# A change to a kernel

A Trainium2 kernel in raw Bass for eight cores. Each change is traced through the code before it is run; then its result is given, and at the end why.

## The inputs

From the reference program:

~~~python
kernel_name = 'mk_sandwich_d1_jaxref_2048_db4f90'
def setup_inputs(seed: int = 0):
    np.random.seed(seed)
    _w = jnp.asarray
    def _L0_attn_setup():
        import jax, jax.numpy as jnp
        import numpy as np
        N_HEADS = 32
        N_KV_HEADS = 8
        ROPE_THETA = 10000.0
        def _rope(x):
            B, S, H, D = x.shape
            inv_freq = 1.0 / ROPE_THETA ** (jnp.arange(0, D, 2, dtype=jnp.float32) / D)
            ang = jnp.arange(S, dtype=jnp.float32)[:, None] * inv_freq[None, :]
            cos = jnp.cos(ang)[None, :, None, :].astype(x.dtype)
            sin = jnp.sin(ang)[None, :, None, :].astype(x.dtype)
            x1 = x[..., 0::2]
            x2 = x[..., 1::2]
            r1 = x1 * cos - x2 * sin
            r2 = x1 * sin + x2 * cos
            return jnp.stack([r1, r2], axis=-1).reshape(B, S, H, D)
        key = jax.random.key(seed)
        ks = jax.random.split(key, 5)
        dim, kv_dim = (2048, 512)
        B, S = (2, 1024)
        s = 0.02
        return {'x': jax.random.normal(ks[0], (B, S, dim), dtype=jnp.float32), 'wq': jax.random.normal(ks[1], (dim, dim), dtype=jnp.float32) * s, 'wk': jax.random.normal(ks[2], (dim, kv_dim), dtype=jnp.float32) * s, 'wv': jax.random.normal(ks[3], (dim, kv_dim), dtype=jnp.float32) * s, 'wo': jax.random.normal(ks[4], (dim, dim), dtype=jnp.float32) * s}
    _L0_attn_in = _L0_attn_setup()
    def _L0_ffn_setup():
        import jax, jax.numpy as jnp
        import numpy as np
        @jax.custom_vjp
        def ste_sign(x):
            return jnp.sign(x)
        def _ste_fwd(x):
            return (jnp.sign(x), None)
        def _ste_bwd(_, g):
            return (g,)
        ste_sign.defvjp(_ste_fwd, _ste_bwd)
        D_MODEL = 2048
        D_HIDDEN = 8192
        key = jax.random.key(seed)
        k_x, k_up, k_dn = jax.random.split(key, 3)
        x = jax.random.normal(k_x, (2, 2048, D_MODEL), dtype=jnp.float32)
        up_weight = jax.random.normal(k_up, (D_HIDDEN, D_MODEL), dtype=jnp.float32) * 0.02
        down_weight = jax.random.normal(k_dn, (D_MODEL, D_HIDDEN), dtype=jnp.float32) * 0.02
        up_scale = jnp.ones((D_HIDDEN,), dtype=jnp.float32)
        down_scale = jnp.ones((D_MODEL,), dtype=jnp.float32)
        output_scale = jnp.ones((1,), dtype=jnp.float32)
        return {'x': x, 'up_weight': up_weight, 'down_weight': down_weight, 'up_scale': up_scale, 'down_scale': down_scale, 'output_scale': output_scale}
    _L0_ffn_in = _L0_ffn_setup()
    _d = {
        "L0_attn_x": _L0_attn_in["x"],
        "L0_attn_wq": _L0_attn_in["wq"],
        "L0_attn_wk": _L0_attn_in["wk"],
        "L0_attn_wv": _L0_attn_in["wv"],
        "L0_attn_wo": _L0_attn_in["wo"],
        "L0_ffn_up_weight": _L0_ffn_in["up_weight"],
        "L0_ffn_down_weight": _L0_ffn_in["down_weight"],
        "L0_ffn_up_scale": _L0_ffn_in["up_scale"],
        "L0_ffn_down_scale": _L0_ffn_in["down_scale"],
        "L0_ffn_output_scale": _L0_ffn_in["output_scale"],
    }
    _x0 = _d["L0_attn_x"]
    _d["L0_attn_x"] = jax.random.normal(jax.random.fold_in(jax.random.key(seed), 1), (2, 4096, 2048), dtype=_x0.dtype)
    del _x0
    return _d
~~~

## The kernel

This version passes the check below. Parts that the changes do not touch are left out, as marked.

~~~python
import numpy as np
from contextlib import ExitStack
import concourse.bass as bass
import concourse.mybir as mybir
from concourse.bass_utils import run_bass_kernel_spmd
F32 = mybir.dt.float32
BF16 = mybir.dt.bfloat16
AF = mybir.ActivationFunctionType
ALU = mybir.AluOpType
ENGINES = ("sync", "gpsimd", "tensor", "vector", "scalar")
KB = 1024
NT = 32
class Prog:
    def __init__(self, nc, block, stack):
        self.nc = nc
        self.block = block
        self.stack = stack
        self.buf = {e: [] for e in ENGINES}
        self.cnt = {}
        self.sems = {}
        self.seen = {e: {} for e in ENGINES}
    def sem(self, name):
        self.sems[name] = self.stack.enter_context(self.nc.semaphore(name))
        self.cnt[name] = 0
    def do(self, eng, fn, sig=None, inc=1):
        if sig is None:
            self.buf[eng].append(("op", fn, None, 0))
            return None
        self.cnt[sig] += inc
        self.buf[eng].append(("op", fn, sig, inc))
        return (sig, self.cnt[sig])
    def wait(self, eng, *toks):
        for tok in toks:
            if tok is None:
                continue
            sig, val = tok
            if val <= 0 or self.seen[eng].get(sig, 0) >= val:
                continue
            self.seen[eng][sig] = val
            self.buf[eng].append(("wait", sig, val))
    def now(self, sig):
        return (sig, self.cnt[sig])
    def v(self, fn):
        return self.do("vector", fn, "v")
    def s(self, fn):
        return self.do("scalar", fn, "s")
    def mm(self, out, lhsT, rhs, start, stop, sig=False):
        return self.do("tensor", lambda e: e.matmul(out, lhsT, rhs, start=start, stop=stop),
                       "t" if sig else None)
    def tr(self, out, in_, ident, sig=False):
        return self.do("tensor", lambda e: e.transpose(out, in_, ident), "t" if sig else None)
    def dma(self, eng, out, in_, sig):
        return self.do(eng, lambda e: e.dma_start(out=out, in_=in_), sig, 16)
    def flush(self):
# ... lines 55 to 70 left out
def build_nc():
    nc = bass.Bass("TRN2", target_bir_lowering=False)
    x = nc.dram_tensor("x", [4096, 2048], F32, kind="ExternalInput")
    wq = nc.dram_tensor("wq", [4 * 128, 8192], F32, kind="ExternalInput")
    wkv = nc.dram_tensor("wkv", [2 * 128, 8192], F32, kind="ExternalInput")
    wo = nc.dram_tensor("wo", [4 * 128, 8192], F32, kind="ExternalInput")
    upw = nc.dram_tensor("upw", [2048, 8192], F32, kind="ExternalInput")
    dnw = nc.dram_tensor("dnw", [2048, 8192], F32, kind="ExternalInput")
    ups = nc.dram_tensor("ups", [128, 64], F32, kind="ExternalInput")
    dns = nc.dram_tensor("dns", [1, 2048], F32, kind="ExternalInput")
    outsc = nc.dram_tensor("outsc", [1, 1], F32, kind="ExternalInput")
    csn = nc.dram_tensor("csn", [4096, 96], F32, kind="ExternalInput")
    ident = nc.dram_tensor("ident", [128, 128], F32, kind="ExternalInput")
    out = nc.dram_tensor("out", [1024, 2048], F32, kind="ExternalOutput")
    xr2sp = nc.dram_tensor("xr2sp", [1024, 2048], F32, kind="Internal")
    xsp = nc.dram_tensor("xsp", [24 * 128, 2048], BF16, kind="Internal")
    base = ((nc.sbuf_base + 63) // 64) * 64
    def at(name, kb, cols, dt, parts=128):
        return nc.alloc_sbuf_tensor_at(name, [parts, cols], dt, offset=base + int(kb * KB))
    stack = ExitStack()
    with stack, nc.Block() as block:
        p = Prog(nc, block, stack)
        for s in ("t", "v", "s", "x0", "x1", "x2", "x3", "cs0", "cs1", "cs2", "cs3", "cso", "c0", "c1", "g", "idl", "wql",
                  "wa0", "wa1", "wa2", "wa3", "wb0", "wb1", "wb2", "wb3", "wf0", "wf1", "wf2", "wf3",
                  "wp1", "wp2", "wp3", "sg0", "sg1", "sg2", "sg3",
                  "xr0", "xr1", "xr2", "xr3", "sp0", "sp1", "sp2", "so", "xs0", "xs1", "xs2", "rl0", "rl1",
                  "cf0", "cf1", "cf2", "cf3"):
            p.sem(s)
# ... lines 99 to 102 left out
        outs_sb = at("outs_sb", 0.625, 1, F32)
        bst = [at(f"bst{i}", 0.6875 + 0.125 * i, 24, F32) for i in range(2)]
        mv = [at(f"mv{i}", 0.9375 + 0.0625 * i, 8, F32) for i in range(2)]
        cs_own = at("cs_own", 1.0625, 8 * 96, F32)
        Z = 4.125
        KT = at("KT", Z, 4 * 4096, BF16)
        VT = at("VT", Z + 32, 4 * 32 * 192, BF16)
        xnT_own = at("xnT_own", Z + 80, 16 * 1024, BF16)
        aoT = [at(f"aoT{i}", Z + 128 + 16 * i, 16 * 512, BF16) for i in range(2)]
        QT = [[at(f"QT{h}{i}", Z + 160 + 8 * h + 4 * i, 4 * 512, BF16) for i in range(2)] for h in range(2)]
        wstg = [at(f"wstg{i}", Z + kb, 2048, F32) for i, kb in enumerate((184, 68, 160, 168))]
        wkv0 = at("wkv0", Z + 112, 16 * 512, BF16)
        wq0 = [at(f"wq0_{i}", Z + 128 + 16 * i, 16 * 512, BF16) for i in range(2)]
        xb = [at(f"xb{i}", Z + kb, 2048, F32) for i, kb in enumerate((16, 24, 184, 68))]
        xn = [at(f"xn{i}", Z + 176 + 4 * i, 2048, BF16) for i in range(2)]
        xnT_rg = [at(f"xnT_rg{i}", Z + 56 + 4 * i, 2048, BF16) for i in range(3)]
        rpS = [at(f"rpS{i}", Z + 192 + 2 * i, 512, F32) for i in range(2)]
        kS = [at(f"kS{i}", Z + 196 + 0.5 * i, 256, BF16) for i in range(2)]
        qS = [at(f"qS{i}", Z + 197 + i, 512, BF16) for i in range(2)]
        cs_rg = [at(f"cs_rg{i}", Z + 199 + 0.375 * i, 96, F32) for i in range(4)]
        wqA = at("wqA", Z + 112, 16 * 512, BF16)
        W2 = at("W2", Z + 176, 16 * 512, BF16)
        xnT_rl = [at(f"xnT_rl{i}", Z + 136 + 4 * i, 2048, BF16) for i in range(2)]
        rpF = [at(f"rpF{i}", Z + 152 + i, 256, F32) for i in range(2)]
        kvF = at("kvF", Z + 154, 512, F32)
        kqF = at("kqF", Z + 156, 1024, BF16)
        cs_f = [at(f"cs_f{i}", Z + 158 + 0.375 * i, 96, F32) for i in range(4)]
        NE = 4
        ex = [at(f"ex{i}", Z + 192 + 2 * i, 1024, BF16) for i in range(NE)]
        nsA = at("nsA", Z + 200, 512, F32)
        den = at("den", Z + 202, 256, F32)
        wo0 = at("wo0", Z + 80, 16 * 512, BF16)
        xn2T = [at("xn2Ta", Z + 96, 16 * 512, BF16), at("xn2Tb", Z + 32, 16 * 512, BF16)]
        yF = [at(f"yF{i}", Z + 112 + 8 * i, 2048, F32) for i in range(2)]
        xn2F = at("xn2F", Z + 160, 2048, BF16)
# ... lines 138 to 153 left out
        tpP = [ps0.enter_context(nc.psum_tensor(f"tpP{i}", [128, 1024], BF16)) for i in range(2)]
        kvP = [ps0.enter_context(nc.psum_tensor(f"kvP{i}", [128, 512], F32)) for i in range(2)]
        qP = [ps0.enter_context(nc.psum_tensor(f"qP{i}", [128, 512], F32)) for i in range(2)]
        ktP = ps0.enter_context(nc.psum_tensor("ktP", [128, 512], BF16))
        qtP = ps0.enter_context(nc.psum_tensor("qtP", [128, 512], BF16))
        t_eb = p.v(lambda e: e.memset(ebias[:], -20.0))
        t_eps = p.v(lambda e: e.memset(epsb[:], 1e-5))
        t_id = p.dma("gpsimd", id_bf[:], ident[:], "idl")
        t_ones = p.do("gpsimd", lambda e: e.memset(
            bass.AP(VT, 64, [[32 * 768, 128], [192, 64], [1, 64]]), 1.0), "g")
        t_x = [None] * NT
        xb_free = [None] * 4
        def load_x(t):
            if t >= NT:
                return
            p.wait("sync", xb_free[t % 4])
            t_x[t] = p.dma("sync", xb[t % 4][:], x[t * 128:(t + 1) * 128, :], "x%d" % (t % 4))
        def load_w(k):
            return p.dma("sync", wstg[k][:], wkv[0:128, k * 2048:(k + 1) * 2048], "sg%d" % k)
        def cast_w(k, t_l, eng):
            p.wait(eng, t_l)
            d = wkv0[:, k * 2048:(k + 1) * 2048]
            if eng == "scalar":
                return p.s(lambda e: e.copy(d, wstg[k][:]))
            return p.v(lambda e: e.tensor_copy(d, wstg[k][:]))
# ... lines 179 to 186 left out
        t_xn = [None] * NT
        xn_free = [None, None]
        def ln_scalars(b, t_st):
            p.wait("vector", *t_st)
            t_ag = p.v(lambda e: e.bn_aggr(mv[b][:, 0:2], bst[b][:]))
            p.wait("vector", t_ag)
            t_ng = p.v(lambda e: e.tensor_scalar(mv[b][:, 5:6], mv[b][:, 0:1], -1.0, None, ALU.mult))
            return ln_rstd(b, t_ag, t_ng)
# ... lines 195 to 205 left out
        def stats(t):
            if t >= NT:
                return
            b = t % 2
            p.wait("vector", t_x[t], bst_free[b])
            t_st = [p.v(lambda e, k=k: e.bn_stats(bst[b][:, k * 6:k * 6 + 6],
                                                  xb[t % 4][:, k * 512:(k + 1) * 512])) for k in range(4)]
            p.wait("vector", *t_st)
            t_ag[t] = p.v(lambda e: e.bn_aggr(mv[b][:, 0:2], bst[b][:]))
            p.wait("vector", t_ag[t])
            t_ng[t] = p.v(lambda e: e.tensor_scalar(mv[b][:, 5:6], mv[b][:, 0:1], -1.0, None, ALU.mult))
        def norm(t):
            if t >= NT:
                return
            b = t % 2
            ln_rstd(b, t_ag[t], t_ng[t])
            p.wait("scalar", t_x[t], xn_free[b])
            t_xn[t] = p.s(lambda e: e.activation(xn[b][:], xb[t % 4][:], AF.Identity,
                                                 bias=mv[b][:, 4:5], scale=mv[b][:, 3:4]))
            bst_free[b] = t_xn[t]
            xb_free[t % 4] = t_xn[t]
# ... lines 227 to 230 left out
        def turn(t):
            if t >= NT:
                return
            b = t % 2
            own = t < 8
            toks = []
            for h in range(2):
                p.wait("tensor", t_xn[t], tp_free[h], t_id)
                t_tp = None
                for j in range(8):
                    ic = h * 8 + j
                    t_tp = p.tr(tpP[h][:, j * 128:(j + 1) * 128], xn[b][:, ic * 128:(ic + 1) * 128],
                                id_bf[:], sig=(j == 7))
                xn_free[b] = t_tp
                if own:
                    dst = bass.AP(xnT_own, h * 8 * 1024 + t * 128, [[16 * 1024, 128], [1024, 8], [1, 128]])
                else:
                    dst = xnT_rg[t % 3][:, h * 1024:(h + 1) * 1024].rearrange("p (i c) -> p i c", c=128)
                p.wait("scalar", t_tp)
                if not own:
                    p.wait("scalar", rg_free[t % 3], t_xs[t - 3], *t_w0)
                tp_free[h] = p.s(lambda e, h=h, dst=dst: e.copy(
                    dst, tpP[h][:].rearrange("p (i c) -> p i c", c=128)))
                toks.append(tp_free[h])
            t_ev[t] = toks
        def spill(t):
            if 8 <= t < NT:
                p.wait("sync", *t_ev[t])
                t_xs[t] = p.dma("sync", xsp[(t - 8) * 128:(t - 7) * 128, :], xnT_rg[t % 3][:], "xs%d" % (t % 3))
        cs_free = [None] * 4
        rp_free = [None]
        def rope(src, n, cs, cso, dst, dst_free, rp, t_src, t_cs, at_=0):
            row = cs.shape[1]
            h = n // 64
            cosA = bass.AP(cs, cso, [[row, 128], [0, h], [1, 32], [0, 2]])
            sinA = bass.AP(cs, cso + 32, [[row, 128], [0, h], [2, 32], [1, 2]])
            col = src[1]
            swap = bass.AP(src[0], col + 1, [[512, 128], [64, h], [2, 32], [-1, 2]])
            p.wait("vector", t_src, t_cs, rp_free[0])
            p.v(lambda e: e.tensor_tensor(rp[0][:, 0:n].rearrange("p (h f q) -> p h f q", h=h, q=2),
                                          src[0][:, col:col + n].rearrange("p (h f q) -> p h f q", h=h, q=2),
                                          cosA, ALU.mult))
            t_b = p.v(lambda e: e.tensor_tensor(rp[1][:, 0:n].rearrange("p (h f q) -> p h f q", h=h, q=2),
                                                swap, sinA, ALU.mult))
            p.wait("vector", t_b, dst_free)
            rp_free[0] = p.v(lambda e: e.tensor_add(dst[:, at_:at_ + n], rp[0][:, 0:n], rp[1][:, 0:n]))
            return t_b, rp_free[0]
        def flip(src, n, dst, t_src, pool, pool_free):
            p.wait("tensor", t_src, pool_free)
            t_f = None
            for j in range(n // 128):
                t_f = p.tr(pool[:, j * 128:(j + 1) * 128], src[:, j * 128:(j + 1) * 128], id_bf[:],
                           sig=(j == n // 128 - 1))
            p.wait("vector", t_f)
            return t_f, p.v(lambda e: e.tensor_copy(dst, pool[:, 0:n].rearrange("p (j c) -> p j c", c=128)))
        def kt_dst(blk, t):
            return bass.AP(KT, blk * 8192 + t * 128, [[4 * 4096, 128], [4096, 2], [1, 128]])
        def vt_dst(blk, t):
            return bass.AP(VT, blk * 12288 + t * 192, [[32 * 768, 128], [6144, 2], [128, 2], [1, 64]])
        def qt_dst(b, t):
            return bass.AP(QT[t // 4][b % 2], (t % 4) * 128, [[4 * 512, 128], [512, 4], [1, 128]])
        t_kv = [None] * NT
        t_rk = [None] * NT
        kv_free = [[None, None], [None, None]]
        kS_free = [None, None]
# ... lines 296 to 299 left out
        def xnT_of(t, ic):
            if t < 8:
                return xnT_own[:, ic * 1024 + t * 128: ic * 1024 + t * 128 + 128]
            return xnT_rg[t % 3][:, ic * 128:(ic + 1) * 128]
        def kv_mm(t):
            b = t % 2
            p.wait("tensor", *kv_free[b])
            for ic in range(16):
                p.wait("tensor", t_ev[t][ic // 8], t_w0[ic // 4])
                t_kv[t] = p.mm(kvP[b][:], xnT_of(t, ic), wkv0[:, ic * 512:(ic + 1) * 512],
                               ic == 0, ic == 15, sig=(ic == 15))
            rg_free[t % 3] = t_kv[t]
        def kv_out(t):
            b = t % 2
            if t < 8:
                t_b, t_rk[t] = rope((kvP[b], 0), 256, cs_own, t * 96, kS[b], kS_free[b], rpS, t_kv[t], t_cso)
            else:
                t_b, t_rk[t] = rope((kvP[b], 0), 256, cs_rg[t % 4], 0, kS[b], kS_free[b], rpS, t_kv[t], t_csr[t])
                cs_free[t % 4] = t_b
            t_vt[0] = t_vt[1] = p.v(lambda e: e.tensor_copy(
                vt_dst(0, t), kvP[b][:, 256:512].rearrange("p (g a c) -> p g a c", g=2, a=2)))
            kv_free[b] = [t_b, t_vt[0]]
        def load_cs(t):
            if t < 8 or t >= NT:
                return
            p.wait("gpsimd", cs_free[t % 4])
            t_csr[t] = p.dma("gpsimd", cs_rg[t % 4][:], csn[t * 128:(t + 1) * 128, :], "cs%d" % (t % 4))
        def k_flip(t):
            kS_free[t % 2], kt_free[0] = flip(kS[t % 2], 256, kt_dst(0, t), t_rk[t], ktP, kt_free[0])
            t_kt[0] = t_kt[1] = kt_free[0]
        t_q0 = [None] * 16
        t_rq0 = [None] * 16
        q_free = [None, None]
        qS_free = [None, None]
        qt_free = [None]
        t_qt = {}
        def q0_mm(i):
            b, t = i // 8, i % 8
            p.wait("tensor", t_wq0[b], q_free[i % 2])
            for ic in range(16):
                t_q0[i] = p.mm(qP[i % 2][:], xnT_own[:, ic * 1024 + t * 128: ic * 1024 + t * 128 + 128],
                               wq0[b][:, ic * 512:(ic + 1) * 512], ic == 0, ic == 15, sig=(ic == 15))
        def q0_rope(i):
            q_free[i % 2], t_rq0[i] = rope((qP[i % 2], 0), 512, cs_own, (i % 8) * 96, qS[i % 2], qS_free[i % 2],
                                           rpS, t_q0[i], t_cso)
        def q0_flip(i):
            qS_free[i % 2], qt_free[0] = flip(qS[i % 2], 512, qt_dst(i // 8, i % 8), t_rq0[i], qtP, qt_free[0])
            t_qt[i // 8, i % 8] = qt_free[0]
        t_wq0 = [None, None]
        def load_wq0(b, after):
            p.wait("gpsimd", after)
            for k in range(4):
                t_wq0[b] = p.dma("gpsimd", wq0[b][:, k * 2048:(k + 1) * 2048],
                                 wq[b * 128:(b + 1) * 128, k * 2048:(k + 1) * 2048], "wql")
        t_w0 = [None] * 4
        stats(0)
        norm(0)
        turn(0)
        t_w0[0] = xb_free[2] = cast_w(0, l_w[0], "vector")
        load_x(2)
# ... lines 360 to 371 left out
        stats(3)
        qi = q_flipped = 0
        for t in range(NT):
            kv_mm(t)
            norm(t + 3)
            load_x(t + 7)
            turn(t + 2)
            spill(t + 2)
            if t == 1:
                load_wq0(0, t_xn[3])
                for c in range(8, 12):
                    load_cs(c)
            if t >= 1:
                k_flip(t - 1)
            if qi > q_flipped:
                q0_flip(qi - 1)
                q_flipped = qi
            kv_out(t)
            stats(t + 4)
            load_cs(t + 4 if t >= 8 else 0)
            if t == 8:
                load_wq0(1, t_kv[8])
            if t >= 8 and qi < 16 and t % 3 != 2:
                q0_mm(qi)
                q0_rope(qi)
                qi += 1
        k_flip(NT - 1)
        if qi == 16 and (1, 7) not in t_qt:
            q0_flip(15)
        p.wait("gpsimd", p.now("s"), p.now("t"), p.now("xs0"), p.now("xs1"), p.now("xs2"))
        t_ones2 = p.do("gpsimd", lambda e: e.memset(
            bass.AP(VT, 64 * 192 + 64, [[32 * 768, 128], [192, 64], [1, 64]]), 1.0), "g")
        stage1 = (p.now("v"), p.now("s"), p.now("t"))
        p.wait("tensor", *stage1)
        ps0.close()
        ps2 = stack.enter_context(ExitStack())
        sc = [ps2.enter_context(nc.psum_tensor(f"sc{i}", [128, 1024], F32)) for i in range(3)]
        pv = ps2.enter_context(nc.psum_tensor("pv", [128, 512], F32))
        fP = ps2.enter_context(nc.psum_tensor("fP", [128, 512], F32))
        fT = fP.ap().bitcast(BF16)
        steps = [(hf, pi, qs, k2) for blk in range(2) for hf in range(2) for pi in range(8 * blk, 8 * blk + 8)
                 for qs in range(2) for k2 in range(16)]
        NS = len(steps)
        t_s = [None] * NS
        t_e = [None] * NS
        t_pv = [None] * NS
        pv_free = [None]
        qt_used = {}
        now = [0]
        vec = [0.0]
        def s_mm(s):
            if s >= NS:
                return
            hf, pi, qs, k2 = steps[s]
            pp, j = pi // 4, pi % 4
            if k2 == 0 and qs == 0 and j == 0:
                for t in range(4 * hf, 4 * hf + 4):
                    p.wait("tensor", t_qt[pp, t])
            if s >= 3:
                p.wait("tensor", t_e[s - 3])
                p.wait("tensor", t_kt[pp], t_vt[pp])
            q_ = QT[hf][pp % 2]
            for c in range(2):
                for r in range(2):
                    k0 = pp * 4096 + (2 * k2 + c) * 128
                    t_s[s] = p.mm(sc[s % 3][:, r * 512 + c * 256:r * 512 + c * 256 + 256],
                                  KT[64 * r:64 * r + 64, k0:k0 + 128],
                                  q_[64 * r:64 * r + 64, j * 512 + qs * 256:j * 512 + qs * 256 + 256],
                                  True, True, sig=(c == 1 and r == 1))
            qt_used[hf, pp] = t_s[s]
        def s_exp(s):
            if s >= NS:
                return
            p.wait("scalar", t_s[s], t_eb, t_pv[s - NE] if s >= NE else None)
            t_e[s] = p.s(lambda e: e.activation(ex[s % NE][:], sc[s % 3][:], AF.Exp,
                                                bias=ebias[:], scale=0.125))
        def s_pv(g):
            for s in (g, g + 1):
                hf, pi, qs, k2 = steps[s]
                pp = pi // 4
                p.wait("tensor", t_e[s], t_ones, t_ones2)
                if k2 == 0:
                    p.wait("tensor", pv_free[0])
                for c in range(2):
                    for r in range(2):
                        o = pp * 6144 + (2 * k2 + c) * 192 + 128 * r
                        p.do("tensor", lambda e, s=s, o=o, r=r, c=c, k2=k2: e.matmul(
                            pv[64 * r:64 * r + 64, 0:256], VT[:, o:o + 64],
                            ex[s % NE][:, r * 512 + c * 256:r * 512 + c * 256 + 256],
                            start=k2 == 0 and c == 0, stop=k2 == 15 and c == 1, skip_group_check=True))
            for s in (g, g + 1):
                k2 = steps[s][3]
                for r in range(2):
                    for c in range(2):
                        k = 2 * r + c
                        t_pv[s] = p.do("tensor", lambda e, s=s, r=r, c=c, k=k, k2=k2: e.matmul(
                            pv[32 * k:32 * k + 32, 256:512], VT[:, 64:96],
                            ex[s % NE][:, r * 512 + c * 256:r * 512 + c * 256 + 256],
                            start=False, stop=k2 == 15, skip_group_check=True), "t" if k == 3 else None)
        ns_free = [None]
        t_ao = {}
        def s_norm(s):
            hf, pi, qs, k2 = steps[s]
            p.wait("vector", t_pv[s], ns_free[0])
            t_a = p.v(lambda e: e.tensor_copy(nsA[:], pv[:]))
            pv_free[0] = t_a
            vec_busy(0.8)
            behind.append(s_divide(t_a, hf, pi, qs))
        def s_divide(t_a, hf, pi, qs):
            yield
            p.wait("vector", t_a)
            for k in range(4):
                p.v(lambda e, k=k: e.tensor_copy(den[32 * k:32 * k + 32, :], nsA[32 * (k ^ 1):32 * (k ^ 1) + 32, 256:512]))
            p.wait("vector", p.now("v"))
            t_d = p.v(lambda e: e.tensor_add(den[:], den[:], nsA[:, 256:512]))
            vec_busy(1.8)
# ... lines 488 to 495 left out
            if pi >= 8:
                p.wait("vector", rl_used[0])
            ns_free[0] = p.v(lambda e: e.tensor_tensor(aoT[hf][:, lo:lo + 256], nsA[:, 0:256], den[:], ALU.mult))
            t_ao[hf, pi] = ns_free[0]
            vec_busy(0.8)
        behind = []
        def vec_busy(us):
            vec[0] = max(vec[0], now[0] + 0.3) + us
            return vec[0]
        def until(at_):
            while now[0] < at_ + 0.2:
                yield
        f_free = [None]
        t_wl = {}
        def load_blk(buf, dst, src, row, waits):
            t_wl[buf] = []
            for k in range(4):
                p.wait("gpsimd", *(waits[k] if waits else ()))
                t_wl[buf].append(p.dma("gpsimd", dst[:, k * 2048:(k + 1) * 2048],
                                       src[row * 128:(row + 1) * 128, k * 2048:(k + 1) * 2048],
                                       "%s%d" % (buf, k)))
        kqF_free = [None]
        kvF_free = [None]
        rl_used = [None]
        def out_of_psum(tk):
            p.wait("vector", tk, kvF_free[0])
            f_free[0] = p.v(lambda e: e.tensor_copy(kvF[:], fP[:]))
        def flip8(dst, t_src):
            p.wait("tensor", t_src, f_free[0])
            t_f = None
            for j in range(8):
                t_f = p.tr(fT[:, j * 128:(j + 1) * 128], kqF[:, j * 128:(j + 1) * 128], id_bf[:], sig=(j == 7))
                if j % 4 == 3:
                    yield 1
            kqF_free[0] = t_f
            p.wait("vector", t_f)
            f_free[0] = p.v(lambda e: e.tensor_copy(dst, fT[:, 0:1024].rearrange("p (a j c) -> p a j c", j=4, c=128)))
            yield from until(vec_busy(1.2))
        def q_pair(b, t0, buf, w_sb):
            tk = None
            for i in range(2):
                t = t0 + i
                p.wait("tensor", f_free[0])
                for ic in range(16):
                    p.wait("tensor", t_wl[buf][ic // 4])
                    tk = p.mm(fP[:], xnT_own[:, ic * 1024 + t * 128: ic * 1024 + t * 128 + 128],
                              w_sb[:, ic * 512:(ic + 1) * 512], ic == 0, ic == 15, sig=(ic == 15))
                    yield 1
                out_of_psum(tk)
                at_ = vec_busy(0.8)
                for h in range(2):
                    t_b, t_r = rope((kvF, h * 256), 256, cs_own, t * 96, kqF, kqF_free[0], rpF, f_free[0], t_cso,
                                    i * 512 + h * 256)
                kvF_free[0] = t_b
                vec_busy(2.6)
                yield from until(at_ if i == 0 else vec[0])
            yield from until(256 * (t0 // 4) + 128 * (b - 1))
            p.wait("vector", qt_used[t0 // 4, b - 2])
            yield from flip8(bass.AP(QT[t0 // 4][b % 2], (t0 % 4) * 128, [[4 * 512, 128], [128, 2], [512, 4], [1, 128]]),
                             t_r)
            t_qt[b, t0] = t_qt[b, t0 + 1] = f_free[0]
            q_last[0] = tk
        q_last = [None]
        t_rl = {}
        t_cf = {}
        rl_free = [None, None]
        cf_free = [None] * 4
        def reload(r):
            if r >= 48:
                return
            t = 8 + r % 24
            p.wait("sync", rl_free[r % 2], t_xs[t])
            t_rl[r] = p.dma("sync", xnT_rl[r % 2][:], xsp[(t - 8) * 128:(t - 7) * 128, :], "rl%d" % (r % 2))
            p.wait("sync", cf_free[r % 4])
            t_cf[r] = p.dma("sync", cs_f[r % 4][:], csn[t * 128:(t + 1) * 128, :], "cf%d" % (r % 4))
        def kv_fill(g, order, n_rl):
            pp = 2 + g
            todo = None
            tk = None
            for t0 in order:
                p.wait("tensor", f_free[0])
                for i in range(2):
                    t = t0 + i
                    r = n_rl + i
                    if t >= 8:
                        p.wait("tensor", t_rl[r])
                    for ic in range(16):
                        p.wait("tensor", t_wl["wb"][2 * g + ic // 8])
                        lhs = (xnT_own[:, ic * 1024 + t * 128: ic * 1024 + t * 128 + 128] if t < 8
                               else xnT_rl[r % 2][:, ic * 128:(ic + 1) * 128])
                        w0 = g * 4096 + ic * 256
                        tk = p.do("tensor", lambda e, lhs=lhs, i=i, ic=ic, w0=w0: e.matmul(
                            fP[:, i * 256:(i + 1) * 256], lhs, W2[:, w0:w0 + 256],
                            start=ic == 0 and i == 0, stop=ic == 15, skip_group_check=True),
                            "t" if ic == 15 else None)
                        yield 0.5
                    if t >= 8:
                        rl_free[r % 2] = rl_used[0] = tk
                        if i == 0:
                            reload(r + 2)
                out_of_psum(tk)
                yield from until(vec_busy(0.8))
                if todo is not None:
                    yield from todo()
                    todo = None
                src = bass.AP(kvF, 128, [[512, 128], [256, 2], [64, 2], [1, 64]])
                dst = bass.AP(VT, pp * 6144 + t0 * 192, [[32 * 768, 128], [192, 2], [128, 2], [1, 64]])
                p.wait("vector", p.now("v"))
                t_vt[pp] = p.v(lambda e, src=src, dst=dst: e.tensor_copy(dst, src))
                for i in range(2):
                    t, r = t0 + i, n_rl + i
                    if t < 8:
                        t_b, t_r = rope((kvF, i * 256), 128, cs_own, t * 96, kqF, kqF_free[0], rpF, t_vt[pp], t_cso,
                                        (t % 8) * 128)
                    else:
                        t_b, t_r = rope((kvF, i * 256), 128, cs_f[r % 4], 0, kqF, kqF_free[0], rpF, t_vt[pp], t_cf[r],
                                        (t % 8) * 128)
                        cf_free[r % 4] = t_b
                kvF_free[0] = t_b
                vec_busy(2.4)
                if t0 >= 8:
                    reload(n_rl + 3)
                    n_rl += 2
                if t0 % 8 == 6:
                    def todo(t0=t0, t_r=t_r):
                        yield from flip8(bass.AP(KT, pp * 4096 + (t0 - 6) * 128,
                                                 [[4 * 4096, 128], [512, 2], [128, 4], [1, 128]]), t_r)
                        t_kt[pp] = f_free[0]
            yield from until(vec[0])
            yield from todo()
            kv_last[g] = tk
            kv_done[g] = True
        kv_last = [None, None]
        kv_done = [False, False]
        def q_fill():
            s1 = (p.now("t"), p.now("v"), p.now("s"))
            p.wait("vector", *[p.now("xs%d" % k) for k in range(3)])
            load_blk("wb", W2, wkv, 1, [s1] * 4)
            load_blk("wa", wqA, wq, 2, [s1] * 4)
            p.wait("sync", *s1)
            for r in range(2):
                reload(r)
            yield from until(10)
            yield from kv_fill(0, range(0, 32, 2), 0)
            for t in (0, 2):
                yield from q_pair(2, t, "wa", wqA)
            yield from kv_fill(1, [*range(8, 32, 2), *range(0, 8, 2)], 24)
            load_blk("wb", W2, wq, 3, [(kv_last[0],)] * 2 + [(kv_last[1],)] * 2)
            for t in (0, 2):
                yield from q_pair(3, t, "wb", W2)
            for t in (4, 6):
                yield from q_pair(2, t, "wa", wqA)
            for t in (4, 6):
                yield from q_pair(3, t, "wb", W2)
            wo_free[0] = [(q_last[0],)] * 4
            load_blk("wf", wo0, wo, 0, wo_free[0])
            load_panels(3, "wp3", [q_last[0]])
            t_qdone[0] = p.now("v")
        t_qdone = [None]
        wo_free = [None]
# ... lines 656 to 663 left out
        def o_acc(t, q, grab):
# ... lines 665 to 669 left out
            for ic in range(16):
                while (0, ic) not in t_ao:
                    yield
                p.wait("tensor", t_wl["wf"][ic // 4], t_ao[0, ic])
                tk = p.mm(fP[:], aoT[0][:, ic * 512 + t * 128: ic * 512 + t * 128 + 128],
                          wo0[:, ic * 512:(ic + 1) * 512], ic == 0, ic == 15, sig=(ic == 15 or (grab and ic % 4 == 3)))
# ... lines 676 to 678 left out
            while t >= 2 and t_n[t - 2] is None:
                yield
            p.wait("vector", tk, yF_free[b], bF_free[b], t_sp[t - 2] if t >= 2 else None)
            f_free[0] = p.v(lambda e: e.tensor_copy(yF[b][:, q * 512:(q + 1) * 512], fP[:]))
            at_ = vec_busy(0.8)
# ... lines 684 to 687 left out
        def o_scalars(b):
            p.wait("vector", p.now("v"))
            t_ag = p.v(lambda e: e.bn_aggr(mv[b][:, 0:2], bst[b][:]))
            p.wait("vector", t_ag)
# ... lines 692 to 697 left out
        def o_norm(t):
            b = t % 2
            y = yF[b]
            def load_xh(c):
                p.wait("sync", xF_free[0], t_xn[NT - 1], qt_used[0, 3])
                return p.dma("sync", xresF[:], x[t * 128:(t + 1) * 128, c * 1024:(c + 1) * 1024], "x0")
            while t >= 1 and t_n[t - 1] is None:
# ... lines 705 to 727 left out
            while t >= 1 and t_x2T[t - 1] is None:
                yield
            p.wait("vector", xn2F_free[0], qt_used[0, 2])
            t_ = p.v(lambda e: e.tensor_scalar(xn2F[:], y[:], mv[b][:, 3:4], mv[b][:, 4:5], ALU.mult, ALU.add))
            bF_free[b] = t_
# ... lines 733 to 735 left out
        def o_turn(t):
            if t_n[t] is None or t_x2T[t] is not None:
                return
            for h in range(2):
                p.wait("tensor", t_n[t], f_free[0])
                t_tp = None
                for j in range(8):
                    t_tp = p.tr(fT[:, j * 128:(j + 1) * 128], xn2F[:, (h * 8 + j) * 128:(h * 8 + j + 1) * 128],
                                id_bf[:], sig=(j == 7))
                    if j % 4 == 3:
                        yield 1
                xn2F_free[0] = t_tp
                p.wait("vector", t_tp)
                f_free[0] = p.v(lambda e, h=h: e.tensor_copy(
                    bass.AP(xn2T[0], h * 8 * 512 + t * 128, [[16 * 512, 128], [512, 8], [1, 128]]),
                    fT[:, 0:1024].rearrange("p (i c) -> p i c", c=128)))
                yield from until(vec_busy(1.0))
            t_x2T[t] = f_free[0]
        def o_fill():
            for a in (0, 2):
                for q in range(4):
                    if a or q:
                        load_blk("wf", wo0, wo, q, wo_free[0])
                    wo_free[0] = [None] * 4
                    for t in (a, a + 1):
                        yield from o_acc(t, q, t == a + 1)
                        if q == 3:
                            behind.append(o_norm(t))
            load_blk("wf", wo0, wo, 0, wo_free[0])
            load_panels(2, "wp2", [wo_free[0][3][0]])
            for t in (2, 3):
                while t_x2T[t] is None:
                    yield
                    yield from o_turn(t)
            load_panels(1, "wp1", [t_n[2], t_n[3], t_sp[2], t_sp[3]])
        credit = [0.0]
        def step():
            credit[0] = min(credit[0] + (1.13 if now[0] < 3 * NS // 4 else 1.25), 4.0)
            while credit[0] > 0:
                c = next(fill, None)
                if c is None:
                    break
                credit[0] -= c
            for g in list(behind):
                if next(g, 1) == 1:
                    behind.remove(g)
        t_wp = [None] * 4
        def load_panels(q, sig, waits):
            p.wait("gpsimd", *waits)
            for k in range(4):
                t_wp[q] = p.dma("gpsimd", wo_q[q][:, k * 2048:(k + 1) * 2048],
                                wo[q * 128:(q + 1) * 128, k * 2048:(k + 1) * 2048], sig)
        def fills():
            yield from q_fill()
            yield from o_fill()
        def ready(s):
            if s >= NS:
                return True
            hf, pi, qs, k2 = steps[s]
            pp = pi // 4
            return pp < 2 or kv_done[pp - 2] and all((pp, t) in t_qt for t in range(4 * hf, 4 * hf + 4))
        fill = fills()
        for s in range(3):
            s_mm(s)
        s_exp(0)
        s_exp(1)
        for g in range(0, NS, 2):
            now[0] = g
            while not ready(g + 4):
                now[0] += 1
                step()
            s_mm(g + 3)
            s_mm(g + 4)
            s_exp(g + 2)
            s_exp(g + 3)
            s_pv(g)
            if g % 16 == 14:
                s_norm(g + 1)
            step()
            now[0] = g + 1
            step()
        while t_x2T[3] is None or behind:
            now[0] += 1
            step()
        ps2.close()
        ps3 = stack.enter_context(ExitStack())
        woP = [ps3.enter_context(nc.psum_tensor(f"woP{i}", [128, 2048], F32)) for i in range(2)]
        wo_free2 = [t_e[NS - 1], p.now("v")]
        xres_free = [None, None]
        t_xn2 = [None] * 8
# ... lines 826 to 828 left out
        t_xr = [None] * 8
        att = (t_s[NS - 1], t_pv[NS - 1], t_e[NS - 1])
        stg_free = [None] * 4
        pan_free = [None, None]
        t_sign = {}
        t_ld = {}
        def stage_w(n, k, sl, eng="sync"):
            src, row = (upw, (n // 8) * 4 + n % 8) if n % 8 < 4 else (dnw, (n // 8) * 4 + n % 8 - 4)
            p.wait(eng, stg_free[sl])
            t_ld[n, k] = p.dma(eng, stg[sl][:], src[row * 128:(row + 1) * 128, k * 2048:(k + 1) * 2048],
                               "sg%d" % sl)
        def sign_w(n, k, sl):
            p.wait("scalar", t_ld[n, k], pan_free[n % 2])
            t_sign[n, k] = p.s(lambda e: e.activation(
                pan[n % 2][:, k * 2048:(k + 1) * 2048], stg[sl][:], AF.Sign))
            stg_free[sl] = t_sign[n, k]
        def load_panel(n):
            for k in range(4):
                stage_w(n, k, k)
                sign_w(n, k, k)
        def load_res(t):
            if t >= 8:
                return
            p.wait("sync", xres_free[t % 2])
            t_xr[t] = p.dma("sync", xres[t % 2][:], x[t * 128:(t + 1) * 128, :], "x%d" % (t % 2))
        def wo_mm(t):
# ... lines 855 to 858 left out
            def one(q, ic):
                p.wait("tensor", *(t_wl["wf"] if q == 0 else [t_wp[q]]))
                p.wait("tensor", t_ao[1, ic])
                toks[q] = p.mm(woP[b][:, q * 512:(q + 1) * 512],
                               aoT[1][:, ic * 512 + tl * 128: ic * 512 + tl * 128 + 128],
                               wo_q[q][:, ic * 512:(ic + 1) * 512], ic == 0, ic == 15, sig=(ic == 15))
# ... lines 865 to 905 left out
        def run(g):
            for _ in g:
                pass
# ... lines 909 to 963 left out
        def up(n, hcl, s_):
            U = (n // 8) % 2
# ... lines 966 to 1060 left out
        for qt in range(4):
            U = qt % 2
# ... lines 1063 to 1115 left out
        while rest:
            add_out(*rest.pop(0))
        p.wait("sync", p.now("so"))
        p.flush()
    return nc
def _heads():
    order = []
    for pp in range(4):
        for j in range(4):
            order += [8 * pp + j, 8 * pp + 4 + j]
    return order
# ... lines 1127 to 1139 left out
    def rows(w):
        return np.ascontiguousarray(np.asarray(w).reshape(16, 128, 512).transpose(1, 0, 2)).reshape(128, 8192)
# ... lines 1142 to 1178 left out
~~~

## The check

Each version is built for the chip and then run in the instruction-level simulator with its race detector on. The run must end, and the outputs must be finite and agree with the reference within bounds. A version can fail by a data race, a semaphore race, a deadlock, NaN or inf, wrong values, a read of memory that it has not written, or a refusal by the build. The simulator fills memory that was never written with NaN and refuses most reads of bytes that still belong to an earlier tile.

## Change 1, to the kernel above

~~~diff
--- before.py
+++ after.py
@@ -106,13 +106,14 @@
         cs_own = at("cs_own", 1.0625, 8 * 96, F32)
         Z = 4.125
         KT = at("KT", Z, 4 * 4096, BF16)
-        VT = at("VT", Z + 32, 4 * 32 * 192, BF16)
+        VT = at("VT", Z + 32, 4 * 32 * 128, BF16)
+        ones = at("ones", 4.0625, 32, BF16)
         xnT_own = at("xnT_own", Z + 80, 16 * 1024, BF16)
         aoT = [at(f"aoT{i}", Z + 128 + 16 * i, 16 * 512, BF16) for i in range(2)]
         QT = [[at(f"QT{h}{i}", Z + 160 + 8 * h + 4 * i, 4 * 512, BF16) for i in range(2)] for h in range(2)]
         wstg = [at(f"wstg{i}", Z + kb, 2048, F32) for i, kb in enumerate((184, 68, 160, 168))]
-        wkv0 = at("wkv0", Z + 112, 16 * 512, BF16)
-        wq0 = [at(f"wq0_{i}", Z + 128 + 16 * i, 16 * 512, BF16) for i in range(2)]
+        wkv0 = at("wkv0", Z + 144, 16 * 512, BF16)
+        wq0 = at("wq0", Z + 128, 16 * 512, BF16)
         xb = [at(f"xb{i}", Z + kb, 2048, F32) for i, kb in enumerate((16, 24, 184, 68))]
         xn = [at(f"xn{i}", Z + 176 + 4 * i, 2048, BF16) for i in range(2)]
         xnT_rg = [at(f"xnT_rg{i}", Z + 56 + 4 * i, 2048, BF16) for i in range(3)]
@@ -127,8 +128,8 @@
         kvF = at("kvF", Z + 154, 512, F32)
         kqF = at("kqF", Z + 156, 1024, BF16)
         cs_f = [at(f"cs_f{i}", Z + 158 + 0.375 * i, 96, F32) for i in range(4)]
-        NE = 4
-        ex = [at(f"ex{i}", Z + 192 + 2 * i, 1024, BF16) for i in range(NE)]
+        NE = 8
+        ex = [at(f"ex{i}", Z + (192 if i < 4 else 56) + 2 * i, 1024, BF16) for i in range(NE)]
         nsA = at("nsA", Z + 200, 512, F32)
         den = at("den", Z + 202, 256, F32)
         wo0 = at("wo0", Z + 80, 16 * 512, BF16)
@@ -159,8 +160,7 @@
         t_eb = p.v(lambda e: e.memset(ebias[:], -20.0))
         t_eps = p.v(lambda e: e.memset(epsb[:], 1e-5))
         t_id = p.dma("gpsimd", id_bf[:], ident[:], "idl")
-        t_ones = p.do("gpsimd", lambda e: e.memset(
-            bass.AP(VT, 64, [[32 * 768, 128], [192, 64], [1, 64]]), 1.0), "g")
+        t_ones = p.do("gpsimd", lambda e: e.memset(ones[:], 1.0), "g")
         t_x = [None] * NT
         xb_free = [None] * 4
         def load_x(t):
@@ -286,7 +286,7 @@
         def kt_dst(blk, t):
             return bass.AP(KT, blk * 8192 + t * 128, [[4 * 4096, 128], [4096, 2], [1, 128]])
         def vt_dst(blk, t):
-            return bass.AP(VT, blk * 12288 + t * 192, [[32 * 768, 128], [6144, 2], [128, 2], [1, 64]])
+            return bass.AP(VT, blk * 8192 + t * 128, [[4 * 4096, 128], [4096, 2], [1, 128]])
         def qt_dst(b, t):
             return bass.AP(QT[t // 4][b % 2], (t % 4) * 128, [[4 * 512, 128], [512, 4], [1, 128]])
         t_kv = [None] * NT
@@ -317,7 +317,7 @@
                 t_b, t_rk[t] = rope((kvP[b], 0), 256, cs_rg[t % 4], 0, kS[b], kS_free[b], rpS, t_kv[t], t_csr[t])
                 cs_free[t % 4] = t_b
             t_vt[0] = t_vt[1] = p.v(lambda e: e.tensor_copy(
-                vt_dst(0, t), kvP[b][:, 256:512].rearrange("p (g a c) -> p g a c", g=2, a=2)))
+                vt_dst(0, t), kvP[b][:, 256:512].rearrange("p (g c) -> p g c", g=2)))
             kv_free[b] = [t_b, t_vt[0]]
         def load_cs(t):
             if t < 8 or t >= NT:
@@ -335,22 +335,18 @@
         t_qt = {}
         def q0_mm(i):
             b, t = i // 8, i % 8
-            p.wait("tensor", t_wq0[b], q_free[i % 2])
+            p.wait("tensor", t_wq0[0], q_free[i % 2])
             for ic in range(16):
                 t_q0[i] = p.mm(qP[i % 2][:], xnT_own[:, ic * 1024 + t * 128: ic * 1024 + t * 128 + 128],
-                               wq0[b][:, ic * 512:(ic + 1) * 512], ic == 0, ic == 15, sig=(ic == 15))
+                               wq0[:, ic * 512:(ic + 1) * 512], ic == 0, ic == 15, sig=(ic == 15))
         def q0_rope(i):
             q_free[i % 2], t_rq0[i] = rope((qP[i % 2], 0), 512, cs_own, (i % 8) * 96, qS[i % 2], qS_free[i % 2],
                                            rpS, t_q0[i], t_cso)
         def q0_flip(i):
             qS_free[i % 2], qt_free[0] = flip(qS[i % 2], 512, qt_dst(i // 8, i % 8), t_rq0[i], qtP, qt_free[0])
             t_qt[i // 8, i % 8] = qt_free[0]
-        t_wq0 = [None, None]
-        def load_wq0(b, after):
-            p.wait("gpsimd", after)
-            for k in range(4):
-                t_wq0[b] = p.dma("gpsimd", wq0[b][:, k * 2048:(k + 1) * 2048],
-                                 wq[b * 128:(b + 1) * 128, k * 2048:(k + 1) * 2048], "wql")
+        t_wq0 = [None]
+        t_wl = {"wa": []}
         t_w0 = [None] * 4
         stats(0)
         norm(0)
@@ -378,7 +374,10 @@
             turn(t + 2)
             spill(t + 2)
             if t == 1:
-                load_wq0(0, t_xn[3])
+                p.wait("gpsimd", t_xn[3])
+                for k in range(4):
+                    t_wq0[0] = p.dma("gpsimd", wq0[:, k * 2048:(k + 1) * 2048],
+                                     wq[0:128, k * 2048:(k + 1) * 2048], "wql")
                 for c in range(8, 12):
                     load_cs(c)
             if t >= 1:
@@ -389,18 +388,18 @@
             kv_out(t)
             stats(t + 4)
             load_cs(t + 4 if t >= 8 else 0)
-            if t == 8:
-                load_wq0(1, t_kv[8])
-            if t >= 8 and qi < 16 and t % 3 != 2:
+            if t == 24:
+                p.wait("gpsimd", t_kv[t])
+                for k in range(4):
+                    t_wl["wa"].append(p.dma("gpsimd", wqA[:, k * 2048:(k + 1) * 2048],
+                                            wq[128:256, k * 2048:(k + 1) * 2048], "wa%d" % k))
+            if t >= 8 and t % 3 == 1:
                 q0_mm(qi)
                 q0_rope(qi)
                 qi += 1
         k_flip(NT - 1)
-        if qi == 16 and (1, 7) not in t_qt:
-            q0_flip(15)
-        p.wait("gpsimd", p.now("s"), p.now("t"), p.now("xs0"), p.now("xs1"), p.now("xs2"))
-        t_ones2 = p.do("gpsimd", lambda e: e.memset(
-            bass.AP(VT, 64 * 192 + 64, [[32 * 768, 128], [192, 64], [1, 64]]), 1.0), "g")
+        if q_flipped < 8:
+            q0_flip(7)
         stage1 = (p.now("v"), p.now("s"), p.now("t"))
         p.wait("tensor", *stage1)
         ps0.close()
@@ -449,23 +448,24 @@
             for s in (g, g + 1):
                 hf, pi, qs, k2 = steps[s]
                 pp = pi // 4
-                p.wait("tensor", t_e[s], t_ones, t_ones2)
+                p.wait("tensor", t_e[s], t_ones)
                 if k2 == 0:
                     p.wait("tensor", pv_free[0])
                 for c in range(2):
                     for r in range(2):
-                        o = pp * 6144 + (2 * k2 + c) * 192 + 128 * r
+                        o = pp * 4096 + (2 * k2 + c) * 128 + 64 * r
                         p.do("tensor", lambda e, s=s, o=o, r=r, c=c, k2=k2: e.matmul(
                             pv[64 * r:64 * r + 64, 0:256], VT[:, o:o + 64],
                             ex[s % NE][:, r * 512 + c * 256:r * 512 + c * 256 + 256],
                             start=k2 == 0 and c == 0, stop=k2 == 15 and c == 1, skip_group_check=True))
-            for s in (g, g + 1):
+        def s_sum(g):
+            for s in range(g, g + 4):
                 k2 = steps[s][3]
                 for r in range(2):
                     for c in range(2):
                         k = 2 * r + c
                         t_pv[s] = p.do("tensor", lambda e, s=s, r=r, c=c, k=k, k2=k2: e.matmul(
-                            pv[32 * k:32 * k + 32, 256:512], VT[:, 64:96],
+                            pv[32 * k:32 * k + 32, 256:512], ones[:],
                             ex[s % NE][:, r * 512 + c * 256:r * 512 + c * 256 + 256],
                             start=False, stop=k2 == 15, skip_group_check=True), "t" if k == 3 else None)
         ns_free = [None]
@@ -506,7 +506,6 @@
             while now[0] < at_ + 0.2:
                 yield
         f_free = [None]
-        t_wl = {}
         def load_blk(buf, dst, src, row, waits):
             t_wl[buf] = []
             for k in range(4):
@@ -549,8 +548,9 @@
                 kvF_free[0] = t_b
                 vec_busy(2.6)
                 yield from until(at_ if i == 0 else vec[0])
-            yield from until(256 * (t0 // 4) + 128 * (b - 1))
-            p.wait("vector", qt_used[t0 // 4, b - 2])
+            if b >= 2:
+                yield from until(256 * (t0 // 4) + 128 * (b - 1))
+                p.wait("vector", qt_used[t0 // 4, b - 2])
             yield from flip8(bass.AP(QT[t0 // 4][b % 2], (t0 % 4) * 128, [[4 * 512, 128], [128, 2], [512, 4], [1, 128]]),
                              t_r)
             t_qt[b, t0] = t_qt[b, t0 + 1] = f_free[0]
@@ -598,8 +598,8 @@
                 if todo is not None:
                     yield from todo()
                     todo = None
-                src = bass.AP(kvF, 128, [[512, 128], [256, 2], [64, 2], [1, 64]])
-                dst = bass.AP(VT, pp * 6144 + t0 * 192, [[32 * 768, 128], [192, 2], [128, 2], [1, 64]])
+                src = bass.AP(kvF, 128, [[512, 128], [256, 2], [1, 128]])
+                dst = bass.AP(VT, pp * 4096 + t0 * 128, [[4 * 4096, 128], [128, 2], [1, 128]])
                 p.wait("vector", p.now("v"))
                 t_vt[pp] = p.v(lambda e, src=src, dst=dst: e.tensor_copy(dst, src))
                 for i in range(2):
@@ -624,19 +624,23 @@
             yield from until(vec[0])
             yield from todo()
             kv_last[g] = tk
-            kv_done[g] = True
+            kv_done[g] = 30 in order or g == 1
         kv_last = [None, None]
         kv_done = [False, False]
         def q_fill():
             s1 = (p.now("t"), p.now("v"), p.now("s"))
             p.wait("vector", *[p.now("xs%d" % k) for k in range(3)])
             load_blk("wb", W2, wkv, 1, [s1] * 4)
-            load_blk("wa", wqA, wq, 2, [s1] * 4)
             p.wait("sync", *s1)
             for r in range(2):
                 reload(r)
-            yield from until(10)
-            yield from kv_fill(0, range(0, 32, 2), 0)
+            for t in (0, 2):
+                yield from q_pair(1, t, "wa", wqA)
+            yield from kv_fill(0, range(0, 16, 2), 0)
+            for t in (4, 6):
+                yield from q_pair(1, t, "wa", wqA)
+            load_blk("wa", wqA, wq, 2, [(q_last[0],)] * 4)
+            yield from kv_fill(0, range(16, 32, 2), 8)
             for t in (0, 2):
                 yield from q_pair(2, t, "wa", wqA)
             yield from kv_fill(1, [*range(8, 32, 2), *range(0, 8, 2)], 24)
@@ -769,13 +773,17 @@
                     yield from o_turn(t)
             load_panels(1, "wp1", [t_n[2], t_n[3], t_sp[2], t_sp[3]])
         credit = [0.0]
-        def step():
-            credit[0] = min(credit[0] + (1.13 if now[0] < 3 * NS // 4 else 1.25), 4.0)
+        def filling(least):
+            if credit[0] < least:
+                return
             while credit[0] > 0:
                 c = next(fill, None)
                 if c is None:
                     break
                 credit[0] -= c
+        def step(s, rate):
+            now[0] = s
+            credit[0] = min(credit[0] + rate, 8.0)
             for g in list(behind):
                 if next(g, 1) == 1:
                     behind.remove(g)
@@ -793,30 +801,33 @@
                 return True
             hf, pi, qs, k2 = steps[s]
             pp = pi // 4
-            return pp < 2 or kv_done[pp - 2] and all((pp, t) in t_qt for t in range(4 * hf, 4 * hf + 4))
+            return pp == 0 or (pp < 2 or kv_done[pp - 2]) and all((pp, t) in t_qt for t in range(4 * hf, 4 * hf + 4))
         fill = fills()
         for s in range(3):
             s_mm(s)
         s_exp(0)
         s_exp(1)
         for g in range(0, NS, 2):
-            now[0] = g
+            now[0] = max(now[0], g)
             while not ready(g + 4):
-                now[0] += 1
-                step()
+                step(now[0] + 1, 2.0)
+                filling(0)
             s_mm(g + 3)
             s_mm(g + 4)
             s_exp(g + 2)
             s_exp(g + 3)
             s_pv(g)
+            if g % 4 == 2:
+                s_sum(g - 2)
             if g % 16 == 14:
                 s_norm(g + 1)
-            step()
-            now[0] = g + 1
-            step()
+            rate = 1.33 if g < 5 * NS // 8 else 1.25
+            step(g, rate)
+            step(g + 1, rate)
+            filling(1 if g % 4 == 2 else 5.5)
         while t_x2T[3] is None or behind:
-            now[0] += 1
-            step()
+            step(now[0] + 1, 2.0)
+            filling(0)
         ps2.close()
         ps3 = stack.enter_context(ExitStack())
         woP = [ps3.enter_context(nc.psum_tensor(f"woP{i}", [128, 2048], F32)) for i in range(2)]
~~~

### Trace

1. The diff, hunk by hunk.
 - Layout: VT shrinks to 4*32*128 bf16; new `ones` (32 bf16) at 4.0625; wkv0 moves to Z+144; wq0 becomes one buffer at Z+128.
 - `NE` goes 4 to 8, with ex4..ex7 at `Z + 56 + 2*i`.
 - `t_ones` now fills `ones`; `vt_dst` and the copy in `kv_out` use stride 128.
 - `q0_mm`, `load_wq0` and `t_wq0`: one block only; `t_wl` is created earlier.
 - Main loop: wq0 load at t == 1, wqA load (semaphores wa0..3) at t == 24, q0 at `t % 3 == 1`.
 - After the loop: the gpsimd wait on s, t, xs0..2 and the `t_ones2` memset are removed.
 - `s_pv` splits off `s_sum`, four steps at a time, reading `ones`.
 - `q_pair` runs for b = 1; kv_fill's VT indices change; `kv_done`, `q_fill`, `step`, `filling`, `ready` and the driver loop change.

2. Low layout. cs_own is 8*96*4 = 3072 bytes, 1.0625 to 4.0625 KiB. `ones` is 64 bytes, 4.0625 to 4.125 = Z. They fit exactly. The top of the map (den at Z+202) does not move.

3. VT. It holds 16384 columns, 32 KiB, Z+32 to Z+64. Block pp is at pp*4096 columns: pp 0 and 1 lie in Z+32..48, pp 2 in Z+48..56, pp 3 in Z+56..64. `vt_dst(0, t)` has row 4*4096 = 16384, steps [4096,2],[1,128], and its source is `"p (g c) -> p g c", g=2`, 2 by 128. The shapes agree. The reader's `o = pp * 4096 + (2 * k2 + c) * 128 + 64 * r` ends at 3*4096 + 31*128 + 64 + 64 = 16384, inside. kv_fill writes `pp * 4096 + t0 * 128` with [128,2],[1,128], the same tile order.

4. Does stage 1 still use Z+56..64? xnT_rg0 and xnT_rg1 are there. VT pp 3 is written by the vector engine in kv_fill(1), after `p.wait("vector", *[p.now("xs%d" % k) for k in range(3)])` in q_fill. That orders the spills before it, and the tensor reads precede it through `tk`.

5. Moved weights. wkv0 at Z+144..160 and wq0 at Z+128..144 lie beside wstg at Z+160 and Z+168 without overlap. wqA at Z+112..128 is now untouched in stage 1 until its load at t == 24. rpF, kvF, kqF and cs_f lie over wkv0: vector writes them after `out_of_psum(tk)` of a later matmul on the same in-order tensor engine, and sync loads cs_f after `p.wait("sync", *s1)`.

6. q0 count. With t >= 8 and t % 3 == 1: t = 10, 13, 16, 19, 22, 25, 28, 31, eight values, so qi ends at 8. Each flip comes one iteration later; the last follows `if q_flipped < 8`. All of t_qt[0, 0..7] are set. Block 1 comes from `q_pair(1, ...)`, guarded by `ready`, which pumps fills until t_qt[1, t] exists.

7. kv_fill split. The first call's order 0..14 consumes r = 0..7 with prefetch up to r = 9; the second starts at n_rl = 8, t = 16, matching `t = 8 + r % 24`. `kv_done[0]` is true only after the second call (30 in its order). This agrees.

8. Sums and the ring of eight. `s_exp(s)` waits t_pv[s-8]. At g = 6, s = 8 needs t_pv[0], set by `s_sum(0)` at g = 2; at g = 10, s = 12 needs t_pv[4], set at g = 6. Never None when needed. In pv, the first matmul of a 16-step group carries start, which by the Trainium skill's PSUM page clears the bits for the bank in the quadrants it writes; the sums follow with start False and overwrite first. At g % 16 == 14, `s_sum(g - 2)` precedes `s_norm(g + 1)`. The group completes before the copy.

9. Where do ex4..ex7 land? Offset 56 + 2*4 = 64, so ex4 is Z+64..66, ex5 Z+66..68, ex6 Z+68..70, ex7 Z+70..72. Stage-1 tenants: xnT_rg2 = Z+56+8 = Z+64..68 (4 KiB), and xb3 and wstg1 = Z+68..76. For xb3, its last reader is the scalar norm and vector stats; scalar waits t_s, and tensor waited stage1 with v and s. Closed for ex6 and ex7.

10. xnT_rg2 has two kinds of reader: kv_mm (tensor) and the spill DMA `t_xs[t] = p.dma("sync", xsp[...], xnT_rg[t % 3][:], "xs2")`. The last tile in slot 2 is t = 29 (30 is slot 0, 31 slot 1). Is spill(29) finished before ex4 is written? The wait in `turn` is `t_xs[t - 3]`: turn(31) waits t_xs[28], turn(30) t_xs[27], turn(29) t_xs[26]. turn(32) returns at `if t >= NT`. So no stage-1 wait covers t_xs[29].

11. Remaining waits. `stage1 = (p.now("v"), p.now("s"), p.now("t"))` has no xs term. The removed block had `p.wait("gpsimd", ..., p.now("xs2"))`, and `t_ones2`, waited by tensor, carried it onward; now nothing does. The only final xs wait left is in q_fill, on vector, plus sync's reload waits. When is q_fill first entered? At g = 0, after two steps, credit is 2.66 and `filling(5.5)` returns. At g = 2, `s_exp(g + 2)` and `s_exp(g + 3)`, that is ex4 and ex5, are emitted before `filling(1 if g % 4 == 2 ...)` runs the first fill. So those waits come later and on other engines.

12. The scalar write of ex[4] waits `t_s[4], t_eb` and no t_pv (s < NE). t_s[4] comes from tensor after stage1, t_e[1] and t_kt/t_vt: v, s, t only. The spill DMA's completion increments xs2, which nobody in that chain observes. The DMA page of the Trainium skill says only the full completion semaphore tells that a transfer has landed; sync's later issue of spills 30 and 31 proves nothing. In time the transfer probably ended long before, but no edge orders its read of Z+64..68 against the writes of ex4 and ex5.

13. Rest of the change: `ones` is written by gpsimd and read by tensor after `t_ones`; legal. The load at t == 24 writes wqA with waited wa0..3. Nothing else found.

14. Weighing. The indices, counts and accumulation order hold, so values would probably be right. The pair spill(29) read of xnT_rg2 and ex4/ex5 write is unordered on every schedule, since the removed gpsimd wait was the edge that reached tensor before stage 2. The race detector should report it, at the first writes of ex4 and ex5. The forecast is a data race.

Verdict before the run: it fails with a data race (chance of passing: 10 in 100).

### Result

The version failed with a data race.

~~~text
RaceCondition: Single-core race (core 0)
WRITE(ex4_105) without proper synchronization with prior op READ(xnT_rg2_78) that updates xs2 to 128, but this WRITE only waited on xs2 >= 112. The prior op is SDMA packets on HWDGE queue of SP (qSPDynamicHW) engines 0,1,2,3,4,5,6,7,8,9,10,11,12,13,14,15 (#57 on engine 0).
Prior Instruction I-275 :  SP DMACopy out=[dt.bfloat16@xsp_set+5505024:[[2048, 128], [1, 2048]]] in=[dt.bfloat16@xnT_rg2_78_set:[[2048, 128], [1, 2048]]] queue=qSPDynamicHW mode=Copy oob_is_err=True cce_op=AluOpType.bypass single_packet=False ant_dge_precooked=True  update:S[xs2]+=16
Current Instruction I-26560 : ACT Activation out=[dt.bfloat16@ex4_105_set:[[1024, 128], [1, 1024]]] in=[dt.float32@sc1_set:[[1024, 128], [1, 1024]], dt.float32@ebias_47_set:[[1, 128], [1, 1]], 0.125, 0] func=ActivationFunctionType.Exp  update:S[s]++1
~~~

## Trying a fix

Steps 10 to 12 found this fault: I-275 is spill(29), the eighth xs2 transfer (8 × 16 = 128), and I-26560 is the exp write of ex4; scalar saw only 112, from spill(26). A repair must give scalar the final spill counts before stage 2.

~~~diff
--- before.py
+++ after.py
@@ -401,4 +401,5 @@
         if q_flipped < 8:
             q0_flip(7)
+        p.wait("scalar", p.now("xs0"), p.now("xs1"), p.now("xs2"))
         stage1 = (p.now("v"), p.now("s"), p.now("t"))
         p.wait("tensor", *stage1)
~~~

All spills are issued by this point and none depends on later scalar work, so the wait ends. Scalar writes ex4 to ex7 itself, after xs2 >= 128; ex6 and ex7 lie outside xnT_rg2, and VT's upper part keeps its vector wait. No space or count changes. The remaining risk is a second fault that the early stop hid, in the rearranged fills, the shared QT buffers or the left-out tenants of Z+64..72. Chance of passing: 86 in 100.

The patched version failed with a data race.

~~~text
RaceCondition: Single-core race (core 0)
WRITE(aoT0_58) without proper synchronization with prior op WRITE(xnT_rl0_91) that updates rl0 to 368, but this WRITE only waited on rl0 >= 352. The prior op is SDMA packets on HWDGE queue of SP (qSPDynamicHW) engines 0,1,2,3,4,5,6,7,8,9,10,11,12,13,14,15 (#148 on engine 0).
Prior Instruction I-480 :  SP DMACopy out=[dt.bfloat16@xnT_rl0_91_set:[[2048, 128], [1, 2048]]] in=[dt.bfloat16@xsp_set+5242880:[[2048, 128], [1, 2048]]] queue=qSPDynamicHW mode=Copy oob_is_err=True cce_op=AluOpType.bypass single_packet=False ant_dge_precooked=True  update:S[rl0]+=16
Current Instruction I-24372 : DVE TensorTensor out=[dt.bfloat16@aoT0_58_set+4096:[[8192, 128], [1, 256]]] in=[dt.float32@nsA_109_set:[[512, 128], [1, 256]], dt.float32@den_110_set:[[256, 128], [1, 256]]] op=AluOpType.mult  update:S[v]++1
~~~

### A second try, on top of the first

The first fault is gone and one that it hid shows. The read from xsp_set+5242880 is tile 28, so I-480 is reload(44): 23 × 16 = 368. I-24372 writes aoT0 at column 4096, head pair 8 in Z+136..137, inside xnT_rl0 at Z+136..140. `rl_used[0]` names only the last tile already multiplied; rl0 = 352 is reload(42). Thus `kv_fill(1, ...)` was unfinished when s_norm ran for pi 8. The change put q_pair(1, ...) ahead of it and altered the pacing, while `ready` asks only for `kv_done[0]` before pp 2. A token for reload(44) alone would still let aoT0 overwrite it before use. A repair must finish kv_fill(1) before any step with pi >= 8; deferring the divide would meet the next s_norm on nsA, so `ready` is the place.

~~~diff
--- before.py
+++ after.py
@@ -803,5 +803,5 @@
             hf, pi, qs, k2 = steps[s]
             pp = pi // 4
-            return pp == 0 or (pp < 2 or kv_done[pp - 2]) and all((pp, t) in t_qt for t in range(4 * hf, 4 * hf + 4))
+            return pp == 0 or (pp < 2 or kv_done[1]) and all((pp, t) in t_qt for t in range(4 * hf, 4 * hf + 4))
         fill = fills()
         for s in range(3):
~~~

At g = 508 the loop issues fills until kv_fill(1) ends, so rl_used[0] then follows the matmuls on reloads 46 and 47 and covers both buffers. Those fills need no later attention step, so no deadlock should arise. q_pair(3, 4) comes after step 511 reads QT[1][1]. A risk remains for aoT1 over rpF and kvF from step 783 if q_pair(3, 6) is late; the earlier filling helps there. Left-out tenants are the other risk. Chance of passing: 78 in 100.

The patched version passed the check.

The run confirms both repairs together in the simulator; the patched version was not run on a chip. It cures both pairs but adds more order than needed: xs0 and xs1 guard no byte of ex4 to ex7, and the gate gives up overlapping the end of `kv_fill(1, ...)` with head pairs 8 and up. "A repair must give scalar the final spill counts" is too strong: moving ex4 to ex7 off the ring would do. "A repair must finish kv_fill(1) before any step" is too: in this layout its tiles reloaded into xnT_rl0 must be multiplied before head pair 8's divide, and those in xnT_rl1 before head pair 12's. `aoT[1]` over rpF and kvF still rests on pacing, since `q_pair(3, ...)` uses them after `kv_fill(1, ...)`; cs_f is read only in `kv_fill`, which the gate puts before those writes.

## Why change 1 failed

First rule: a compute engine may rewrite a buffer that a DMA reads only after it knows that this read is complete, as it does once that DMA's full count has reached the engine, by its own wait or through a chain of waits. The DMA page of the Trainium skill says that only the full semaphore count shows that the transfer is done, so the chip has no ordering either; whether the read is ever that late is not run. Before the change no printed ex overlapped xnT_rg2, and the VT memset over it waited `p.now("xs2")` itself.

Second rule: a wait on `rl_used[0]` covers only what was issued when the line was built. It frees Z+136..144 for `aoT[0]` only once the matmuls on the last reloads, 46 and 47, are already in the program. Nothing printed stated that before the change; the pace of the fills, with no `q_pair(1, ...)` in them, put `kv_fill(1, ...)` early enough. Here a later wait alone is no cure: both users need the bytes, and either the reload lands on finished output or the output lands on a tile still to be multiplied. With the buffers left where they are, the fill has to come earlier in the program, and `kv_done[1]` in `ready` states that instead of leaving it to the rates.

The trace in hindsight. The forecast of a data race was right, and steps 10 and 11 decided it; both hold, step 11's timing included: at g = 0 credit is 2.66 < 5.5, and at g = 2 `s_exp(g + 2)` is emitted before `filling`.

One clause is false: step 14 says that the removed gpsimd wait "was the edge that reached tensor before stage 2", but tensor first waits `t_ones2` in `s_pv(0)`, after `s_mm(4)`. Even if kept, it would not have ordered ex4, since `s_exp(4)` waits only `t_s[4]` and `t_eb` when NE is 8. The first message confirms the missing edge of step 12 for ex4, not its guess about time; ex5 over the other half of xnT_rg2 is likely the same fault, but no message names it.

The trace missed the second fault. Step 7 checked the tile numbers of the split `kv_fill` and step 13 wrote "Nothing else found", but no step asked whether the reloads still ended before `aoT[0]` reached their bytes. Step 14's "values would probably be right" is therefore not supported: `aoT[0]` and a tile still to be multiplied shared bytes. The patched version supports the indices and counts of steps 3, 6, 7 and 8, whose lines it leaves as they were, apart from `ready`. The buffer lists of steps 2 and 9 cannot cover the left-out allocations.

To carry over. When a change removes an instruction together with its waits and places new buffers over a ring that DMAs read, count the ring's last DMA per slot and find a wait for that final value on the path to each new writer. When it also adds work to paced fills, find every buffer whose reuse relies on a fill having been issued by then, and state that as a condition.
